# A change to a kernel

A Trainium2 kernel in raw Bass. Each change is traced through the code before it is run; then its result is given, and at the end why.

## The inputs

From the reference program:

~~~python
kernel_name = 'mk_dlrm_tower_d1_rec_r8_0800b3'
~~~

The reference program's inputs, by name, type and shape:

~~~text
r_dense_t: float32 [512, 256]
ids: int32 [512, 26]
tbl_0: float32 [1250, 64]
tbl_1: float32 [12500, 64]
tbl_2: float32 [12500, 64]
tbl_3: float32 [1250, 64]
tbl_4: float32 [1000, 64]
tbl_5: float32 [1000, 64]
tbl_6: float32 [12500, 64]
tbl_7: float32 [1250, 64]
tbl_8: float32 [1250, 64]
tbl_9: float32 [1250, 64]
tbl_10: float32 [1000, 64]
tbl_11: float32 [12500, 64]
tbl_12: float32 [1000, 64]
tbl_13: float32 [1000, 64]
tbl_14: float32 [1000, 64]
tbl_15: float32 [125000, 64]
tbl_16: float32 [1250, 64]
tbl_17: float32 [125000, 64]
tbl_18: float32 [1250, 64]
tbl_19: float32 [125000, 64]
tbl_20: float32 [12500, 64]
tbl_21: float32 [12500, 64]
tbl_22: float32 [1000, 64]
tbl_23: float32 [1000, 64]
tbl_24: float32 [12500, 64]
tbl_25: float32 [1000, 64]
W_top1: float32 [768, 512]
b_top1: float32 [512]
W_top2: float32 [512, 256]
b_top2: float32 [256]
W_top3: float32 [256, 1]
L0_rec_Wd: float32 [128, 256]
L0_rec_gd: float32 [128]
L0_rec_bd: float32 [128]
L0_rec_Ws: float32 [128, 64]
L0_rec_gs: float32 [128]
L0_rec_bs: float32 [128]
L0_rec_Wsi: float32 [32, 26]
L0_rec_gsi: float32 [32]
L0_rec_bsi: float32 [32]
L0_rec_Wl: float32 [512, 528]
L0_rec_gl: float32 [512]
L0_rec_bl: float32 [512]
~~~

## The kernel

This version passes the check below. Parts that the changes do not touch are left out, as marked.

~~~python
import numpy as np
import concourse.bass as bass
from concourse import mybir
from contextlib import ExitStack
BATCH = 512
N_SP = 26
D_SP = 64
E = 128
PROJ = 32
D_DENSE = 256
MAXD = 512
DIMS = 384
H1, H2 = 512, 256
EPS = 1e-5
P = 128
WAKE = 8
TILES = BATCH // P
HALF = P // 2
GROUPS = HALF * N_SP // P
CHUNKS = 4
EX = HALF // CHUNKS
SLOTS = 2 * EX // 4
COLS = EX * PROJ
LAST_OF = [((EX * (m + 1)) * N_SP - 1) // P for m in range(CHUNKS)]
PAIRS = [list(range(0 if m == 0 else LAST_OF[m - 1] + 1, LAST_OF[m] + 1)) for m in range(CHUNKS)]
NEEDS = [list(range(EX * m * N_SP // P, LAST_OF[m] + 1)) for m in range(CHUNKS)]
FIRST_EX = [P * g // N_SP for g in range(GROUPS)]
SPAN = max((P * g + P - 1) // N_SP - FIRST_EX[g] + 1 for g in range(GROUPS))
PAIR_CHUNKS = PROJ // 2 * PROJ // P
EXTRA = 2 + 2 * PROJ
GRAM = 2 + PROJ
DUP = PROJ // 2
ZB = 2 + (GRAM + DUP) * PROJ
def feature_pairs():
    k = 1 + np.arange(PAIR_CHUNKS)[:, None, None] * 4 + np.arange(4)[None, :, None]
    first = np.broadcast_to(np.arange(PROJ)[None, None, :], (PAIR_CHUNKS, 4, PROJ))
    return first.reshape(PAIR_CHUNKS, P), ((first + k) % PROJ).reshape(PAIR_CHUNKS, P), \
        np.broadcast_to(k, first.shape).reshape(PAIR_CHUNKS, P)
def example_order():
    order = np.zeros(P, np.int64)
    for b in range(P):
        half, m, i = b // HALF, b % HALF // EX, b % EX
        order[32 * (i % 4) + SLOTS * m + (EX // 4) * half + i // 4] = b
    return order
def dlrm_tower(nc, table, ids, first, setup_a, setup_b, w_pairs, w_dense_token, w_top1, w_top1_dense, w_top2, dense, w_dense, out):
    F32, I32 = mybir.dt.float32, mybir.dt.int32
    ALU, ACT, AX = mybir.AluOpType, mybir.ActivationFunctionType, mybir.AxisListType
    HT = H1 // P
    ctx = ExitStack()
    with ctx:
        def sb(name, shape, dt=F32):
            return ctx.enter_context(nc.sbuf_tensor(name, shape, dt))
        def bank(name, cols=512):
            return ctx.enter_context(nc.psum_tensor(name, [P, cols], F32))
        def sem(name):
            return ctx.enter_context(nc.semaphore(name))
# ... lines 57 to 59 left out
        F = sb("first_sb", [P, first.shape[1]])
        A = sb("setup_a_sb", [P, setup_a.shape[1]])
        B = sb("setup_b_sb", [P, setup_b.shape[1]])
        f_at, a_at, b_at = [0], [0], [0]
        def part(of, at, n):
            at[0] += n
            return of[:, at[0] - n:at[0]]
# ... lines 67 to 104 left out
        w1_d = sb("w1_d", [P, 2, H1])
        w2 = sb("w2", [P, HT, H2])
        bias1 = sb("bias1", [P, HT])
        bias_row = sb("bias_row", [1, H1])
        dn = sb("dn", [P, 2, BATCH])
# ... lines 110 to 112 left out
        x_std = sb("x_std", [P, BATCH])
        h1_dense = sb("h1_dense", [P, HT, BATCH])
        rows_t = sb("rows_t", [P, 4, P])
        prod = sb("prod", [P, 4, 2, D_SP])
# ... lines 117 to 124 left out
        tok = sb("tok", [P, 2, 2 * EX, GRAM])
        grams = sb("grams", [P, GRAM, CHUNKS * SLOTS])
        zb = sb("zb", [P, ZB])
        zp = sb("zp", [P, PAIR_CHUNKS * P])
        zt = sb("zt", [P, PAIR_CHUNKS + 1, P])
        zc_loop = sb("zc", [P, 4, P])
        zc_last = sb("zc_last", [P, 4, P])
        z_sq = sb("z_sq", [P, 4, P])
        z_sum = sb("z_sum", [P, P])
        z_std = sb("z_std", [P, P])
        z_inv = sb("z_inv", [P, P])
        h1_pre = sb("h1_pre", [P, HT, P])
        h1 = sb("h1", [P, HT, P])
        h2 = sb("h2", [P, H2 // P, P])
        y_sb = sb("y_sb", [1, BATCH])
        p_rt = bank("p_rt")
        p_q = bank("p_q")
        p_mix = bank("p_mix")
        p_y = bank("p_y", 1024)
        p_g = bank("p_g")
        p_a = bank("p_a")
        p_b = bank("p_b")
        def sems(*names):
            return [ctx.enter_context(nc.semaphore(name)) for name in names]
        ids_in, first_in, a_in, b_in, wp_in, w1_in, w1_d_in, w2_in, wd_in, dn_in = sems(
# ... lines 150 to 154 left out
        wsi_ready, wsc_ready, quad_ready, wd_ready, proj_ready, bs_ready, select_ready, x_ready = sems(
            "wsi_ready", "wsc_ready", "quad_ready", "wd_ready", "proj_ready", "bs_ready", "select_ready", "x_ready")
        dense_done, dense_out, pair_means, extra_mean, pairs_ready, wf_ready, bias_ready, top_ready = sems(
            "dense_done", "dense_out", "pair_means", "extra_mean", "pairs_ready", "wf_ready", "bias_ready", "top_ready")
        bias_out, bias_turned, share_ready = sems("bias_out", "bias_turned", "share_ready")
        gathered = sems(*[f"gathered{m}" for m in range(CHUNKS)])
        rt_done, rt_out, q_done, prod_done, q_red, q_rooted, q_inverted, rows_scaled, mix_done, mix_out = sems(
            "rt_done", "rt_out", "q_done", "prod_done", "q_red", "q_rooted", "q_inverted", "rows_scaled",
# ... lines 163 to 165 left out
        z_turned, zb_made, zt_done, zt_out, zc_done, zc_out, z_squared, z_summed, zvar_done, z_rooted = sems(
            "z_turned", "zb_made", "zt_done", "zt_out", "zc_done", "zc_out", "z_squared", "z_summed", "zvar_done",
            "z_rooted")
        z_inverted, h1_done, h1_scaled, h1_summed, h1_out, h2_done, h2_out, out_done, out_put, stored = sems(
            "z_inverted", "h1_done", "h1_scaled", "h1_summed", "h1_out", "h2_done", "h2_out", "out_done", "out_put",
            "stored")
        block = ctx.enter_context(nc.Block())
        def back(t, m, k):
            return (t, m - k) if k <= m else (t - 1, m - k + CHUNKS)
        def real(t, m=0):
            return not isinstance(t, int) or 0 <= t < TILES
        def n(t, m=0):
            return CHUNKS * t + m + 1
        def free_after(eng, sem, count):
            if not isinstance(count, int) or count > 0:
                eng.wait_ge(sem, count)
        def places(t):
            last = isinstance(t, int) and t == TILES - 1
            return (p_mix, p_rt, zc_last) if last else (p_a, p_b, zc_loop)
        def chunk_cols(g, m):
            lo = max(FIRST_EX[g], EX * m)
            hi = min((P * g + P - 1) // N_SP, EX * m + EX - 1) + 1
            return (lo - EX * m) * PROJ, (hi - EX * m) * PROJ, lo - FIRST_EX[g], hi - FIRST_EX[g]
        @block.sync
        def _(sp):
            sp.dma_start(ids_sb[:, :, :], ids).then_inc(ids_in, 16)
            sp.dma_start(F[:, :], first).then_inc(first_in, 16)
            sp.dma_start(wd[:, :, :], w_dense).then_inc(wd_in, 16)
            sp.dma_start(dn[:, :, :], dense).then_inc(dn_in, 16)
            sp.dma_start(A[:, :], setup_a).then_inc(a_in, 16)
            sp.dma_start(w1_d[:, :, :], w_top1_dense).then_inc(w1_d_in, 16)
# ... lines 197 to 200 left out
            for k in range(3):
                sp.dma_start(w1[:, k, :], w_top1[:, k, :]).then_inc(w1_in, 16)
            for k in range(HT // 2):
                sp.dma_start(w2[:, 2 * k:2 * k + 2, :], w_top2[:, 2 * k:2 * k + 2, :]).then_inc(w2_in, 16)
            sp.wait_ge(out_put, TILES)
# ... lines 206 to 208 left out
        def _(pool):
            pool.wait_ge(ids_in, 16)
            pool.tensor_tensor(idx[:, :, :], ids_sb[:, 0:TILES, :],
                               ids_sb[:, TILES:TILES + 1, :].broadcast_to([P, TILES, 2 * GROUPS]), ALU.add)\
                .then_inc(idx_made, 1)
            pool.wait_ge(idx_made, 1)
            for t in range(TILES):
                for m in range(CHUNKS):
                    if t:
                        pool.wait_ge(mix_done, n(t - 1, min(m + 1, CHUNKS - 1)))
                    for g in PAIRS[m]:
                        for half in range(2):
                            c = half * GROUPS + g
                            pool.indirect_dma_start(
                                out=rows[:, g, half, :], out_offset=None, in_=table,
# ... lines 224 to 226 left out
        def _(pe):
# ... lines 228 to 231 left out
            pe.matmul(p_rt[:, 0:P], centre, ws2, start=True, stop=True)
            pe.matmul(p_rt[:, P:2 * P], ws2, centre, start=True, stop=True).then_inc(ws_centred, 1)
            pe.wait_ge(wsi_ready, 1)
            pe.matmul(p_q[D_SP:D_SP + 1, 0:PROJ], ones[0:N_SP, 0:1], wsi_c[:, :], start=True, stop=True)\
# ... lines 236 to 238 left out
            for k in range(2):
                mm = pe.matmul(p_a[:, :], wd[:, k, :], dn[:, k, :], start=(k == 0), stop=(k == 1))
            mm.then_inc(x_proj, 1)
            pe.wait_ge(wsc_ready, 1)
            pe.matmul(p_mix[:, 0:P], wsc[:, :], wsc[:, :], start=True, stop=True).then_inc(ws_ws, 1)
            pe.wait_ge(x_squared, 1)
            pe.matmul(p_b[:, :], ones[:, :], x_sq[:, :], start=True, stop=True).then_inc(x_var, 1)
            def dense_share(h):
                at = {0: p_y[:, 0:BATCH], 1: p_y[:, BATCH:2 * BATCH], 2: p_g[:, :], 3: p_b[:, :]}[h]
                pe.wait_ge(w1_d_in, 16)
                if h == 3:
                    pe.wait_ge(x_rooted, 1)
                for k in range(2):
                    mm = pe.matmul(at, w1_d[:, k, h * P:(h + 1) * P], dn[:, k, :], start=(k == 0), stop=(k == 1))
                mm.then_inc(dense_done, 1)
            def extra_weights(chunks):
                pe.wait_ge(select_ready, 1)
                pe.wait_ge(bias_ready, 1)
                pe.wait_ge(wp_in, 32)
                for c in chunks:
                    pe.matmul(p_b[0:EXTRA, :], m_sel[:, c, :], wp[:, c, :], start=(c == 0), stop=False)
                if PAIR_CHUNKS - 1 in chunks:
                    pe.matmul(p_b[0:EXTRA, :], m_x[:, :], wx[:, :], start=False, stop=True).then_inc(extra_done, 1)
            def top_bias():
                pe.wait_ge(dense_out, HT)
                pe.wait_ge(b_in, 16)
                pe.wait_ge(w1_in, 48)
                for k in range(3):
                    mm = pe.matmul(p_b[0:1, :], bl[:, k:k + 1], w1[:, k, :], start=(k == 0), stop=(k == 2))
                mm.then_inc(bias_done, 1)
            def turn_bias():
                pe.wait_ge(bias_out, 1)
                for h in range(HT):
                    mm = pe.matmul(p_b[:, h * P:(h + 1) * P], bias_row[:, h * P:(h + 1) * P], ones[0:1, :],
                                   start=True, stop=True)
                mm.then_inc(bias_turned, 1)
            def transpose_rows(t, m):
                pe.wait_ge(gathered[m], 32 * len(PAIRS[m]) * (t + 1))
                for i, g in enumerate(PAIRS[m]):
                    mm = pe.transpose(p_rt[:, i * P:(i + 1) * P],
                                      rows[:, g, :, :].rearrange("p h d -> p (h d)"), ident)
                mm.then_inc(rt_done, 1)
            def quad_rows(t, m):
                pe.wait_ge(rt_out, n(t, m))
                for i in range(len(PAIRS[m])):
                    mm = pe.matmul(p_q[:, i * P:(i + 1) * P], rows_t[:, i, :], quad[:, :], start=True, stop=True)
                mm.then_inc(q_done, 1)
            def mix_tables(t, m):
                pe.wait_ge(rows_scaled, n(t, m))
                for i, g in enumerate(NEEDS[m]):
                    lo, hi, j0, j1 = chunk_cols(g, m)
                    mm = pe.matmul(p_mix[:, lo:hi], rows[:, g, :, :].rearrange("p h d -> p (h d)"),
                                   proj[:, g, j0:j1, :], start=(i == 0), stop=(i == len(NEEDS[m]) - 1),
                                   skip_group_check=True)
                mm.then_inc(mix_done, 1)
            def widen(t, m):
                for half in range(2):
                    pe.wait_ge(mix_out, 2 * n(t, m) - 1 + half)
                    free_after(pe, tok_made, 2 * n(t, m) - 3 + half)
                    pe.matmul(p_y[:, half * COLS:(half + 1) * COLS], ws_g[:, :],
                              mix[:, half, :, :].rearrange("p b q -> p (b q)"), start=True, stop=True)\
                        .then_inc(y_done, 1)
            def token_products(t, m):
                pe.wait_ge(tok_made, 2 * n(t, m))
                pe.wait_ge(x_put, n(t, m))
                free_after(pe, gram_out, n(t, m) - 1)
                for b in range(2 * EX):
                    j, s = b % 4, (EX // 4) * (b // EX) + b % EX // 4
                    mm = pe.matmul(p_g[32 * j:32 * j + 32, s * GRAM:(s + 1) * GRAM], tok[:, m % 2, b, 2:GRAM],
                                   tok[:, m % 2, b, :], start=True, stop=True)
                mm.then_inc(gram_done, 1)
            def turn_features(t):
                to, to_b, _ = places(t)
                pe.wait_ge(zb_made, t + 1)
                if to is p_a:
                    free_after(pe, out_put, t)
                pe.transpose(to_b[0:EXTRA, 0:P], zb[:, 0:EXTRA], ident)
                pe.matmul(to_b[0:1, 0:P], ones[:, 0:1], xt[:, bass.ds(t * P, P)], start=True, stop=True)
                for c in range(PAIR_CHUNKS):
                    mm = pe.transpose(to[:, c * P:(c + 1) * P], zp[:, c * P:(c + 1) * P], ident)
                mm.then_inc(zt_done, 1)
            def interact(t, blocks=range(4)):
                to, _, _ = places(t)
                pe.wait_ge(zt_out, t + 1)
                for o in blocks:
                    for c in range(PAIR_CHUNKS):
                        pe.matmul(to[:, o * P:(o + 1) * P], wp[:, c, o * P:(o + 1) * P], zt[:, c, :],
                                  start=(c == 0), stop=False)
                    mm = pe.matmul(to[:, o * P:(o + 1) * P], wf[:, o * P:(o + 1) * P],
                                   zt[0:EXTRA, PAIR_CHUNKS, :], start=False, stop=True)
                if 3 in blocks:
                    mm.then_inc(zc_done, 1)
            def feature_variance(t):
                _, to_b, _ = places(t)
                pe.wait_ge(z_summed, t + 1)
                pe.matmul(to_b[:, 0:P], ones[:, :], z_sum[:, :], start=True, stop=True).then_inc(zvar_done, 1)
            def top1(t, blocks=range(HT)):
                to, _, zc = places(t)
                pe.wait_ge(zc_out, t + 1)
                for h in blocks:
                    for k in range(3):
                        mm = pe.matmul(to[:, h * P:(h + 1) * P], w1[:, k, h * P:(h + 1) * P], zc[:, k, :],
                                       start=(k == 0), stop=(k == 2))
                if HT - 1 in blocks:
                    mm.then_inc(h1_done, 1)
            def top2(t):
                _, to_b, _ = places(t)
                pe.wait_ge(h1_out, t + 1)
                for o in range(H2 // P):
                    for k in range(HT):
                        mm = pe.matmul(to_b[:, o * P:(o + 1) * P], w2[:, k, o * P:(o + 1) * P], h1[:, k, :],
                                       start=(k == 0), stop=(k == HT - 1))
                mm.then_inc(h2_done, 1)
            def top3(t):
                to, _, _ = places(t)
                pe.wait_ge(h2_out, t + 1)
                for k in range(H2 // P):
                    mm = pe.matmul(to[0:1, 0:P], w3[:, k:k + 1], h2[:, k, :], start=(k == 0), stop=(k == 1))
                mm.then_inc(out_done, 1)
            def step(t, m):
                before, third = back(t, m, 1), back(t, m, 3)
                if real(t):
                    transpose_rows(t, m)
                if m == 0 and isinstance(t, int) and t == 0:
                    dense_share(2)
                if m == 1 and real(t - 2):
                    feature_variance(t - 2)
                if real(*before):
                    mix_tables(*before)
                if m == 0 and real(t - 2):
                    interact(t - 2)
                if m == 2 and real(t - 2):
                    top2(t - 2)
                if real(t):
                    quad_rows(t, m)
                if m == 3 and real(t - 1):
                    turn_features(t - 1)
                if real(*third):
                    token_products(*third)
                if m == 1 and real(t - 2):
                    top1(t - 2)
                if m == 2 and real(t - 2):
                    top3(t - 2)
                if real(*before):
                    widen(*before)
            dense_share(0)
            pe.wait_ge(a_in, 16)
            pe.wait_ge(quad_ready, 1)
            pe.wait_ge(bs_ready, 1)
            pe.wait_ge(proj_ready, 1)
            dense_share(1)
            step(0, 0)
            dense_share(3)
            pe.wait_ge(dense_out, 2)
            step(0, 1)
            top_bias()
            pe.wait_ge(proj_ready, 2)
            step(0, 2)
            turn_bias()
            extra_weights([0, 1])
            step(0, 3)
            extra_weights([2, 3])
            step(1, 0)
            step(1, 1)
            step(1, 2)
            pe.wait_ge(x_ready, TILES)
            pe.wait_ge(wf_ready, 1)
            step(1, 3)
            pe.wait_ge(pairs_ready, PAIR_CHUNKS)
            pe.wait_ge(top_ready, 3)
            pe.wait_ge(w2_in, 32)
            with pe.Fori(2, TILES) as t:
                for m in range(CHUNKS):
                    step(t, m)
            t, u = TILES - 1, TILES - 2
            token_products(t, 1)
            mix_tables(t, 3)
            interact(u, [0])
            widen(t, 3)
            token_products(t, 2)
            interact(u, [1, 2])
            token_products(t, 3)
            interact(u, [3])
            turn_features(t)
            feature_variance(u)
            top1(u, [0, 1])
            interact(t)
            top1(u, [2, 3])
            top1(t, [0, 1])
            feature_variance(t)
            top1(t, [2, 3])
            top2(u)
            top3(u)
            top2(t)
            top3(t)
        @block.scalar
        def _(act):
            act.wait_ge(first_in, 16)
            act.activation(q_std[:, 0, 0:1], eps, ACT.Sqrt)
            act.wait_ge(x_proj, 1)
            act.activation(x_sq[:, :], p_a[:, :], ACT.Square, scale=float(E) ** -0.5).then_inc(x_squared, 1)
            act.wait_ge(x_var, 1)
            act.activation(x_std[:, :], p_b[:, :], ACT.Sqrt, bias=eps).then_inc(x_rooted, 1)
            def rows_out(t, m):
                act.wait_ge(rt_done, n(t, m))
                w = len(PAIRS[m]) * P
                act.activation(rows_t[:, 0:len(PAIRS[m]), :], p_rt[:, 0:w], ACT.Copy).then_inc(rt_out, 1)
            def mix_move(t, m):
                act.wait_ge(mix_done, n(t, m))
                for half in range(2):
                    act.activation(mix[0:D_SP, half, :, :].rearrange("p b q -> p (b q)"),
                                   p_mix[half * D_SP:(half + 1) * D_SP, :], ACT.Copy).then_inc(mix_out, 1)
            def row_root(t, m):
                act.wait_ge(q_red, n(t, m))
                k = len(PAIRS[m])
                act.activation(q_std[:, 0:k, :], q_var[:, 0:k, :], ACT.Sqrt, bias=eps).then_inc(q_rooted, 1)
            def gram_move(t, m):
                if m == 0:
                    free_after(act, zb_made, t)
                act.wait_ge(gram_done, n(t, m))
                act.activation(grams[:, :, m * SLOTS:(m + 1) * SLOTS].rearrange("p c s -> p s c"),
                               p_g[:, 0:SLOTS * GRAM].rearrange("p (s c) -> p s c", c=GRAM),
                               ACT.Copy).then_inc(gram_out, 1)
            def put_dense_token(t, m):
                if isinstance(t, int):
                    act.wait_ge(x_ready, t + 1)
                src = xt[:, bass.ds(t * P, P)].rearrange("p (j s) -> p s j", j=4)[:, m * SLOTS:(m + 1) * SLOTS, :]
                act.activation(tok[:, m % 2, :, 0].rearrange("p (s j) -> p s j", j=4), src, ACT.Copy)\
                    .then_inc(x_put, 1)
            def square(t, m):
                for half in range(2):
                    act.wait_ge(y_done, 2 * n(t, m) - 1 + half)
                    act.activation(sq[:, half * COLS:(half + 1) * COLS], p_y[:, half * COLS:(half + 1) * COLS],
                                   ACT.Square, scale=float(PROJ) ** -0.5).then_inc(y_squared, 1)
            def token_root(t, m):
                act.wait_ge(y_red, 2 * n(t, m))
                act.activation(y_std[:, :], y_var[:, :], ACT.Sqrt, bias=eps).then_inc(y_rooted, 1)
            def dense_move(h):
                act.wait_ge(dense_done, h + 1)
                at = {0: p_y[:, 0:BATCH], 1: p_y[:, BATCH:2 * BATCH], 2: p_g[:, :], 3: p_b[:, :]}[h]
                act.activation(h1_dense[:, h, :], at, ACT.Copy).then_inc(dense_out, 1)
            def centre_extra():
                act.wait_ge(extra_mean, 1)
                act.activation(wf[:, :], p_b[0:EXTRA, :], ACT.Identity, bias=less_mean_x).then_inc(wf_ready, 1)
            def scale_pairs(c):
                act.wait_ge(pair_means, 1)
                act.wait_ge(extra_done, 1)
                act.activation(wp[:, c, :], wp[:, c, :], ACT.Identity, bias=less_mean[:, c:c + 1],
                               scale=aa[:, c:c + 1]).then_inc(pairs_ready, 1)
            def bias_move():
                act.wait_ge(bias_done, 1)
                act.activation(bias_row[:, :], p_b[0:1, :], ACT.Copy).then_inc(bias_out, 1)
            def add_bias(h):
                act.wait_ge(bias_ready, 1)
                act.activation(h1_dense[:, h, :], h1_dense[:, h, :], ACT.Identity, bias=bias1[:, h:h + 1])\
                    .then_inc(share_ready, 1)
            def scale_top(k):
                act.wait_ge(bias_done, 1)
                act.activation(w1[:, k, :], w1[:, k, :], ACT.Copy, scale=gl[:, k:k + 1]).then_inc(top_ready, 1)
            def features_out(t):
                to, to_b, _ = places(t)
                act.wait_ge(zt_done, t + 1)
                act.activation(zt[:, 0:PAIR_CHUNKS, :], to[:, :], ACT.Copy)
                act.activation(zt[0:EXTRA, PAIR_CHUNKS, :], to_b[0:EXTRA, 0:P], ACT.Copy).then_inc(zt_out, 1)
            def interactions_out(t):
                to, _, zc = places(t)
                act.wait_ge(zc_done, t + 1)
                act.activation(zc[:, :, :], to[:, :], ACT.Copy).then_inc(zc_out, 1)
                act.wait_ge(zc_out, t + 1)
                act.activation(z_sq[:, :, :], zc[:, :, :], ACT.Square, scale=float(MAXD) ** -0.5).then_inc(z_squared, 1)
            def feature_root(t):
                _, to_b, _ = places(t)
                act.wait_ge(zvar_done, t + 1)
                act.activation(z_std[:, :], to_b[:, 0:P], ACT.Sqrt, bias=eps).then_inc(z_rooted, 1)
            def relu1(t):
                act.wait_ge(h1_summed, t + 1)
                act.activation(h1[:, :, :], h1_pre[:, :, :], ACT.Relu).then_inc(h1_out, 1)
            def relu2(t):
                _, to_b, _ = places(t)
                act.wait_ge(h2_done, t + 1)
                for o in range(H2 // P):
                    i = act.activation(h2[:, o, :], to_b[:, o * P:(o + 1) * P], ACT.Relu, bias=b2[:, o:o + 1])
                i.then_inc(h2_out, 1)
            def outputs(t):
                to, _, _ = places(t)
                act.wait_ge(out_done, t + 1)
                act.activation(y_sb[:, bass.ds(t * P, P)], to[0:1, 0:P], ACT.Copy).then_inc(out_put, 1)
            def step(t, m, early=None, between=None):
                before, second, third = (back(t, m, k) for k in (1, 2, 3))
                if real(t):
                    rows_out(t, m)
                if m == 0 and isinstance(t, int) and t == 0:
                    dense_move(2)
                if m == 1 and real(t - 2):
                    feature_root(t - 2)
                if real(*second):
                    token_root(*second)
                if real(*before):
                    mix_move(*before)
                if m == 0 and real(t - 2):
                    interactions_out(t - 2)
                if m == 2 and real(t - 2):
                    relu2(t - 2)
                if m == 3 and real(t - 1):
                    features_out(t - 1)
                if early:
                    early()
                if real(t):
                    row_root(t, m)
                if real(*third):
                    gram_move(*third)
                if m == 2 and real(t - 2):
                    outputs(t - 2)
                if between:
                    between()
                if real(*before):
                    put_dense_token(*before)
                    square(*before)
                if m == 1 and real(t - 2):
                    relu1(t - 2)
            dense_move(0)
            dense_move(1)
            step(0, 0)
            step(0, 1, lambda: dense_move(3))
            bias_move()
            step(0, 2, lambda: scale_top(0), lambda: scale_top(1))
            step(0, 3, lambda: scale_top(2), lambda: add_bias(0))
            step(1, 0, lambda: scale_pairs(0), lambda: scale_pairs(1))
            step(1, 1, lambda: centre_extra(), lambda: scale_pairs(2))
            step(1, 2, lambda: scale_pairs(3), lambda: add_bias(1))
            step(1, 3, lambda: add_bias(2), lambda: add_bias(3))
            with act.Fori(2, TILES) as t:
                for m in range(CHUNKS):
                    step(t, m)
            t, u = TILES - 1, TILES - 2
            token_root(t, 2)
            mix_move(t, 3)
            gram_move(t, 1)
            put_dense_token(t, 3)
            square(t, 3)
            gram_move(t, 2)
            token_root(t, 3)
            gram_move(t, 3)
            interactions_out(u)
            features_out(t)
            feature_root(u)
            interactions_out(t)
            relu1(u)
            feature_root(t)
            relu2(u)
            outputs(u)
            relu1(t)
            relu2(t)
            outputs(t)
        @block.vector
        def _(dve):
            steps = [0]
            def done(i):
                steps[0] += 1
                i.then_inc(dve_step, 1)
                dve.wait_ge(dve_step, steps[0])
            dve.memset(ones[:, :], 1.0).then_inc(ones_made, 1)
            dve.memset(tok[:, :, :, 1], 1.0)
            dve.memset(zb[:, 0:1], 0.0)
            done(dve.memset(zb[:, 1:2], 1.0))
            dve.wait_ge(first_in, 16)
            mean_t, mean_r = small[0:N_SP, 0:1], small[:, 8:8 + GROUPS]
            done(dve.tensor_reduce(mean_t, wsi_t, AX.X, ALU.add))
            done(dve.tensor_scalar(mean_t, mean_t, 1.0 / PROJ, None, ALU.mult))
            dve.tensor_scalar(wsi_c[:, :], wsi_t, mean_t, None, ALU.subtract).then_inc(wsi_ready, 1)
            dve.wait_ge(wd_in, 16)
            mean_d = small[:, 24:26]
            done(dve.tensor_reduce(mean_d, wd[:, :, :], AX.X, ALU.add))
            done(dve.tensor_scalar(mean_d, mean_d, 1.0 / E, None, ALU.mult))
            dve.tensor_tensor(wd[:, :, :], wd[:, :, :], mean_d.unsqueeze(2).broadcast_to([P, 2, E]),
                              ALU.subtract).then_inc(wd_ready, 1)
            dve.wait_ge(ws_centred, 1)
            dve.tensor_copy(wsc[:, :], p_rt[:, 0:P]).then_inc(wsc_ready, 1)
            dve.wait_ge(a_in, 16)
            dve.tensor_tensor(ws_g[0:D_SP, :], p_rt[0:D_SP, P:2 * P], gs_row[0:D_SP, :], ALU.mult)
            done(dve.tensor_reduce(mean_r, wsi_rows, AX.X, ALU.add))
            done(dve.tensor_scalar(mean_r, mean_r, 1.0 / PROJ, None, ALU.mult))
            done(dve.tensor_tensor(wsi_rows, wsi_rows, mean_r.unsqueeze(2).broadcast_to([P, GROUPS, PROJ]),
                                   ALU.subtract))
            def make_proj(g0, g1):
                wide = [P, g1 - g0, SPAN, PROJ]
                dve.tensor_tensor(proj[:, g0:g1, :, :], wsi_rows[:, g0:g1, :].unsqueeze(2).broadcast_to(wide),
                                  own[:, g0:g1, :].unsqueeze(3).broadcast_to(wide), ALU.mult).then_inc(proj_ready, 1)
            make_proj(0, LAST_OF[0] + 1)
            dve.wait_ge(ws_ws, 1)
            dve.tensor_tensor(quad[:, :], p_mix[:, 0:P], same_half, ALU.mult).then_inc(quad_ready, 1)
            dve.tensor_copy(ws_g[D_SP:D_SP + 1, :], bs_row)
            dve.wait_ge(col_sums, 1)
# ... lines 632 to 634 left out
            i.then_inc(bs_ready, 1)
            def dense_token(t):
                at = slice(t * P, (t + 1) * P)
                dve.wait_ge(x_rooted, 1)
                done(dve.reciprocal(xt[:, at], x_std[:, at]))
                done(dve.tensor_tensor(xt[:, at], xt[:, at], p_a[:, at], ALU.mult))
                dve.tensor_scalar(xt[:, at], xt[:, at], gd, bd, ALU.mult, ALU.add).then_inc(x_ready, 1)
            def selectors():
# ... lines 643 to 653 left out
                dve.scalar_tensor_tensor(out=m_x[:, :], in0=hot_x[:, 1, :], scalar=gb_x[:, 1:2], in1=m_x[:, :],
                                         op0=ALU.mult, op1=ALU.add).then_inc(select_ready, 1)
            def pair_sums(chunks):
                dve.wait_ge(wp_in, 32)
                for c in chunks:
                    i = dve.tensor_reduce(row_sum[:, c:c + 1], wp[:, c, :], AX.X, ALU.add)
                if PAIR_CHUNKS - 1 in chunks:
                    done(i)
                    dve.scalar_tensor_tensor(out=less_mean, in0=row_sum, scalar=-1.0 / MAXD, in1=aa, op0=ALU.mult,
                                             op1=ALU.mult).then_inc(pair_means, 1)
            def extra_sums():
                dve.wait_ge(extra_done, 1)
                done(dve.tensor_reduce(row_sum_x, p_b[0:EXTRA, :], AX.X, ALU.add))
                dve.tensor_scalar(less_mean_x, row_sum_x, -1.0 / MAXD, None, ALU.mult).then_inc(extra_mean, 1)
            def finish_bias():
                dve.wait_ge(bias_turned, 1)
                dve.tensor_tensor(bias1[:, :], p_b[:, :].rearrange("p (h c) -> p h c", c=P)[:, :, 0], b1, ALU.add)\
                    .then_inc(bias_ready, 1)
# ... lines 672 to 684 left out
            def token_variance(t, m):
                for half in range(2):
                    dve.wait_ge(y_squared, 2 * n(t, m) - 1 + half)
                    dve.tensor_reduce(y_var[:, half * EX:(half + 1) * EX],
                                      sq[:, half * COLS:(half + 1) * COLS].rearrange("p (b q) -> p b q", q=PROJ),
                                      AX.X, ALU.add).then_inc(y_red, 1)
            def make_tokens(t, m):
                dve.wait_ge(y_rooted, n(t, m))
                dve.reciprocal(y_inv[:, :], y_std[:, :]).then_inc(y_inverted, 1)
                dve.wait_ge(y_inverted, n(t, m))
                free_after(dve, gram_done, n(t, m) - 2)
                for half in range(2):
                    b = slice(half * EX, (half + 1) * EX)
                    dve.tensor_tensor(tok[:, m % 2, b, 2:GRAM],
                                      p_y[:, half * COLS:(half + 1) * COLS].rearrange("p (b q) -> p b q", q=PROJ),
                                      y_inv[:, b].unsqueeze(2).broadcast_to([P, EX, PROJ]), ALU.mult)\
                        .then_inc(tok_made, 1)
            def features(t):
                dve.wait_ge(gram_out, n(t, CHUNKS - 1))
                free_after(dve, zt_done, t)
                dve.transpose(zb[:, 2:2 + GRAM * PROJ], grams[:, :, :].rearrange("p c s -> p (c s)"))\
                    .then_inc(z_turned, 1)
                dve.wait_ge(z_turned, 2 * t + 1)
                at = 2 + GRAM * PROJ
                dve.tensor_copy(zb[:, at:at + DUP * PROJ], zb[:, 2 + 2 * PROJ:2 + (2 + DUP) * PROJ])\
                    .then_inc(z_turned, 1)
                dve.wait_ge(z_turned, 2 * t + 2)
                base = zb[:, EXTRA + PROJ:EXTRA + PROJ + 1]
                diagonals = bass.AP(base.tensor, base.offset, [base.ap[0], [PROJ, PROJ // 2], [PROJ + 1, PROJ]])
                dve.tensor_copy(zp[:, :].rearrange("p (k q) -> p k q", q=PROJ), diagonals).then_inc(zb_made, 1)
            def sum_squares(t):
                dve.wait_ge(z_squared, t + 1)
                dve.tensor_reduce(z_sum[:, :], z_sq[:, :, :].rearrange("p o b -> p b o"), AX.X, ALU.add)\
                    .then_inc(z_summed, 1)
            def invert_deviation(t):
                dve.wait_ge(z_rooted, t + 1)
                dve.reciprocal(z_inv[:, :], z_std[:, :]).then_inc(z_inverted, 1)
            def first_layer(t):
                to, _, _ = places(t)
                dve.wait_ge(z_inverted, t + 1)
                dve.wait_ge(h1_done, t + 1)
                free_after(dve, h1_out, t)
                dve.tensor_tensor(h1_pre[:, :, :], to[:, :].rearrange("p (h b) -> p h b", h=HT),
                                  z_inv[:, :].unsqueeze(1).broadcast_to([P, HT, P]), ALU.mult).then_inc(h1_scaled, 1)
                dve.wait_ge(h1_scaled, t + 1)
                dve.tensor_tensor(h1_pre[:, :, :], h1_pre[:, :, :], h1_dense[:, :, bass.ds(t * P, P)], ALU.add)\
                    .then_inc(h1_summed, 1)
            def step(t, m, between=None):
                before, second = (back(t, m, k) for k in (1, 2))
                if real(*second):
                    make_tokens(*second)
                if m == 1 and real(t - 2):
                    invert_deviation(t - 2)
                if real(t):
                    scale_rows(t, m)
                if m == 0 and real(t - 2):
                    sum_squares(t - 2)
                if m == 1 and real(t - 2):
                    first_layer(t - 2)
                if m == 2 and real(t - 1):
                    features(t - 1)
                if between:
                    between()
                if real(*before):
                    token_variance(*before)
            dve.wait_ge(b_in, 16)
            selectors()
            dense_token(0)
            dense_token(1)
            step(0, 0)
            dense_token(2)
            step(0, 1, lambda: make_proj(LAST_OF[0] + 1, GROUPS))
            pair_sums([0, 1])
            step(0, 2, lambda: finish_bias())
            pair_sums([2, 3])
            step(0, 3, lambda: dense_token(3))
            step(1, 0, lambda: extra_sums())
            for m in range(1, CHUNKS):
                step(1, m)
            dve.wait_ge(share_ready, HT)
            with dve.Fori(2, TILES) as t:
                for m in range(CHUNKS):
                    step(t, m)
            t, u = TILES - 1, TILES - 2
            make_tokens(t, 2)
            token_variance(t, 3)
            make_tokens(t, 3)
            features(t)
            sum_squares(u)
            invert_deviation(u)
            sum_squares(t)
            first_layer(u)
            invert_deviation(t)
            first_layer(t)
def kernel(**inputs):
    import concourse.bacc as bacc
    from concourse.bass_utils import run_bass_kernel_spmd
    x = {k: np.asarray(v) for k, v in inputs.items()}
    tables = [x[f"tbl_{k}"] for k in range(N_SP)]
    table = np.concatenate(tables, axis=0)
    starts = np.cumsum([0] + [t.shape[0] for t in tables[:-1]]).astype(np.int32)
    def cols(*parts):
        out = []
        for p in parts:
            p = np.asarray(p, np.float32).reshape(p.shape[0], -1)
            out.append(np.concatenate([p, np.zeros((P - p.shape[0], p.shape[1]), np.float32)]))
        return np.ascontiguousarray(np.concatenate(out, axis=1))
    def halves(v, k):
        return v.reshape(k, P).T
    flat = np.arange(GROUPS * P).reshape(GROUPS, P)
    of_table, of_example = flat % N_SP, flat // N_SP
    offsets = np.tile(starts[of_table].T, (1, 2))
    ids = x["ids"].reshape(TILES, 2 * GROUPS, P).transpose(2, 0, 1)
    ids = np.ascontiguousarray(np.concatenate([ids, offsets[:, None, :]], axis=1)).astype(np.int32)
    wsi, ws = x["L0_rec_Wsi"], x["L0_rec_Ws"]
    eye = np.eye(P, dtype=np.float32)
    half_of = np.arange(P) // D_SP
    own = (of_example.T[:, :, None] == np.array(FIRST_EX)[None, :, None] + np.arange(SPAN)).astype(np.float32)
    first_in = cols(eye - np.float32(1 / P), np.concatenate([ws, ws], axis=1), wsi.T,
                    np.full((P, 1), EPS, np.float32))
    setup_a = cols(eye, (half_of[:, None] == half_of) / np.float32(E), np.broadcast_to(x["L0_rec_gs"], (P, E)),
                   wsi.T[of_table.T], own, np.broadcast_to(x["L0_rec_bs"], (P, E)))
    first, second, k = feature_pairs()
# ... lines 808 to 838 left out
    args = [nc.dram_tensor(k, v.shape, mybir.dt.from_np(v.dtype), kind="ExternalInput").ap()
            for k, v in arrays.items()]
    out = nc.dram_tensor("out_y", (1, BATCH), mybir.dt.float32, kind="ExternalOutput").ap()
# ... lines 842 to 848 left out
~~~

## The check

Each version is built for the chip and then run in the instruction-level simulator with its race detector on. The run must end, and the outputs must be finite and agree with the reference within bounds. A version can fail by a data race, a semaphore race, a deadlock, NaN or inf, wrong values, a read of memory that it has not written, or a refusal by the build. The simulator fills memory that was never written with NaN and refuses most reads of bytes that still belong to an earlier tile.

## Change 1, to the kernel above

~~~diff
--- before.py
+++ after.py
@@ -134,7 +134,8 @@
         z_std = sb("z_std", [P, P])
         z_inv = sb("z_inv", [P, P])
         h1_pre = sb("h1_pre", [P, HT, P])
-        h1 = sb("h1", [P, HT, P])
+        h1_loop = sb("h1", [P, HT, P])
+        h1_last = sb("h1_last", [P, HT, P])
         h2 = sb("h2", [P, H2 // P, P])
         y_sb = sb("y_sb", [1, BATCH])
         p_rt = bank("p_rt")
@@ -181,7 +182,7 @@
                 eng.wait_ge(sem, count)
         def places(t):
             last = isinstance(t, int) and t == TILES - 1
-            return (p_mix, p_rt, zc_last) if last else (p_a, p_b, zc_loop)
+            return (p_mix, p_rt, zc_last, h1_last) if last else (p_a, p_b, zc_loop, h1_loop)
         def chunk_cols(g, m):
             lo = max(FIRST_EX[g], EX * m)
             hi = min((P * g + P - 1) // N_SP, EX * m + EX - 1) + 1
@@ -308,8 +309,10 @@
                                    tok[:, m % 2, b, :], start=True, stop=True)
                 mm.then_inc(gram_done, 1)
             def turn_features(t):
-                to, to_b, _ = places(t)
+                to, to_b, _, _ = places(t)
                 pe.wait_ge(zb_made, t + 1)
+                if isinstance(t, int) and t == 0:
+                    pe.wait_ge(wf_ready, 1)
                 if to is p_a:
                     free_after(pe, out_put, t)
                 pe.transpose(to_b[0:EXTRA, 0:P], zb[:, 0:EXTRA], ident)
@@ -318,7 +321,7 @@
                     mm = pe.transpose(to[:, c * P:(c + 1) * P], zp[:, c * P:(c + 1) * P], ident)
                 mm.then_inc(zt_done, 1)
             def interact(t, blocks=range(4)):
-                to, _, _ = places(t)
+                to, _, _, _ = places(t)
                 pe.wait_ge(zt_out, t + 1)
                 for o in blocks:
                     for c in range(PAIR_CHUNKS):
@@ -329,11 +332,11 @@
                 if 3 in blocks:
                     mm.then_inc(zc_done, 1)
             def feature_variance(t):
-                _, to_b, _ = places(t)
+                _, to_b, _, _ = places(t)
                 pe.wait_ge(z_summed, t + 1)
                 pe.matmul(to_b[:, 0:P], ones[:, :], z_sum[:, :], start=True, stop=True).then_inc(zvar_done, 1)
             def top1(t, blocks=range(HT)):
-                to, _, zc = places(t)
+                to, _, zc, _ = places(t)
                 pe.wait_ge(zc_out, t + 1)
                 for h in blocks:
                     for k in range(3):
@@ -341,16 +344,17 @@
                                        start=(k == 0), stop=(k == 2))
                 if HT - 1 in blocks:
                     mm.then_inc(h1_done, 1)
-            def top2(t):
-                _, to_b, _ = places(t)
+            def top2(t, blocks=range(H2 // P)):
+                _, to_b, _, h1 = places(t)
                 pe.wait_ge(h1_out, t + 1)
-                for o in range(H2 // P):
+                for o in blocks:
                     for k in range(HT):
                         mm = pe.matmul(to_b[:, o * P:(o + 1) * P], w2[:, k, o * P:(o + 1) * P], h1[:, k, :],
                                        start=(k == 0), stop=(k == HT - 1))
-                mm.then_inc(h2_done, 1)
+                if H2 // P - 1 in blocks:
+                    mm.then_inc(h2_done, 1)
             def top3(t):
-                to, _, _ = places(t)
+                to, _, _, _ = places(t)
                 pe.wait_ge(h2_out, t + 1)
                 for k in range(H2 // P):
                     mm = pe.matmul(to[0:1, 0:P], w3[:, k:k + 1], h2[:, k, :], start=(k == 0), stop=(k == 1))
@@ -395,14 +399,14 @@
             pe.wait_ge(proj_ready, 2)
             step(0, 2)
             turn_bias()
-            extra_weights([0, 1])
             step(0, 3)
-            extra_weights([2, 3])
+            extra_weights([0])
             step(1, 0)
+            extra_weights([1, 2])
             step(1, 1)
+            extra_weights([3])
             step(1, 2)
             pe.wait_ge(x_ready, TILES)
-            pe.wait_ge(wf_ready, 1)
             step(1, 3)
             pe.wait_ge(pairs_ready, PAIR_CHUNKS)
             pe.wait_ge(top_ready, 3)
@@ -416,18 +420,17 @@
             interact(u, [0])
             widen(t, 3)
             token_products(t, 2)
-            interact(u, [1, 2])
+            interact(u, [1, 2, 3])
             token_products(t, 3)
-            interact(u, [3])
+            feature_variance(u)
+            top1(u)
             turn_features(t)
-            feature_variance(u)
-            top1(u, [0, 1])
             interact(t)
-            top1(u, [2, 3])
+            top2(u, [0])
             top1(t, [0, 1])
             feature_variance(t)
             top1(t, [2, 3])
-            top2(u)
+            top2(u, [1])
             top3(u)
             top2(t)
             top3(t)
@@ -496,31 +499,32 @@
                 act.wait_ge(bias_done, 1)
                 act.activation(w1[:, k, :], w1[:, k, :], ACT.Copy, scale=gl[:, k:k + 1]).then_inc(top_ready, 1)
             def features_out(t):
-                to, to_b, _ = places(t)
+                to, to_b, _, _ = places(t)
                 act.wait_ge(zt_done, t + 1)
                 act.activation(zt[:, 0:PAIR_CHUNKS, :], to[:, :], ACT.Copy)
                 act.activation(zt[0:EXTRA, PAIR_CHUNKS, :], to_b[0:EXTRA, 0:P], ACT.Copy).then_inc(zt_out, 1)
             def interactions_out(t):
-                to, _, zc = places(t)
+                to, _, zc, _ = places(t)
                 act.wait_ge(zc_done, t + 1)
                 act.activation(zc[:, :, :], to[:, :], ACT.Copy).then_inc(zc_out, 1)
                 act.wait_ge(zc_out, t + 1)
                 act.activation(z_sq[:, :, :], zc[:, :, :], ACT.Square, scale=float(MAXD) ** -0.5).then_inc(z_squared, 1)
             def feature_root(t):
-                _, to_b, _ = places(t)
+                _, to_b, _, _ = places(t)
                 act.wait_ge(zvar_done, t + 1)
                 act.activation(z_std[:, :], to_b[:, 0:P], ACT.Sqrt, bias=eps).then_inc(z_rooted, 1)
             def relu1(t):
+                _, _, _, h1 = places(t)
                 act.wait_ge(h1_summed, t + 1)
                 act.activation(h1[:, :, :], h1_pre[:, :, :], ACT.Relu).then_inc(h1_out, 1)
             def relu2(t):
-                _, to_b, _ = places(t)
+                _, to_b, _, _ = places(t)
                 act.wait_ge(h2_done, t + 1)
                 for o in range(H2 // P):
                     i = act.activation(h2[:, o, :], to_b[:, o * P:(o + 1) * P], ACT.Relu, bias=b2[:, o:o + 1])
                 i.then_inc(h2_out, 1)
             def outputs(t):
-                to, _, _ = places(t)
+                to, _, _, _ = places(t)
                 act.wait_ge(out_done, t + 1)
                 act.activation(y_sb[:, bass.ds(t * P, P)], to[0:1, 0:P], ACT.Copy).then_inc(out_put, 1)
             def step(t, m, early=None, between=None):
@@ -563,10 +567,10 @@
             bias_move()
             step(0, 2, lambda: scale_top(0), lambda: scale_top(1))
             step(0, 3, lambda: scale_top(2), lambda: add_bias(0))
-            step(1, 0, lambda: scale_pairs(0), lambda: scale_pairs(1))
-            step(1, 1, lambda: centre_extra(), lambda: scale_pairs(2))
-            step(1, 2, lambda: scale_pairs(3), lambda: add_bias(1))
-            step(1, 3, lambda: add_bias(2), lambda: add_bias(3))
+            step(1, 0, lambda: add_bias(1), lambda: add_bias(2))
+            step(1, 1, lambda: add_bias(3), None)
+            step(1, 2, lambda: scale_pairs(0), lambda: scale_pairs(1))
+            step(1, 3, lambda: centre_extra(), lambda: [scale_pairs(2), scale_pairs(3)])
             with act.Fori(2, TILES) as t:
                 for m in range(CHUNKS):
                     step(t, m)
@@ -578,16 +582,16 @@
             square(t, 3)
             gram_move(t, 2)
             token_root(t, 3)
+            interactions_out(u)
             gram_move(t, 3)
-            interactions_out(u)
+            feature_root(u)
             features_out(t)
-            feature_root(u)
+            relu1(u)
             interactions_out(t)
-            relu1(u)
             feature_root(t)
             relu2(u)
+            relu1(t)
             outputs(u)
-            relu1(t)
             relu2(t)
             outputs(t)
         @block.vector
@@ -720,7 +724,7 @@
                 dve.wait_ge(z_rooted, t + 1)
                 dve.reciprocal(z_inv[:, :], z_std[:, :]).then_inc(z_inverted, 1)
             def first_layer(t):
-                to, _, _ = places(t)
+                to, _, _, _ = places(t)
                 dve.wait_ge(z_inverted, t + 1)
                 dve.wait_ge(h1_done, t + 1)
                 free_after(dve, h1_out, t)
@@ -752,15 +756,15 @@
             dense_token(0)
             dense_token(1)
             step(0, 0)
-            dense_token(2)
-            step(0, 1, lambda: make_proj(LAST_OF[0] + 1, GROUPS))
-            pair_sums([0, 1])
+            make_proj(LAST_OF[0] + 1, GROUPS)
+            step(0, 1, lambda: pair_sums([0]))
             step(0, 2, lambda: finish_bias())
-            pair_sums([2, 3])
-            step(0, 3, lambda: dense_token(3))
-            step(1, 0, lambda: extra_sums())
-            for m in range(1, CHUNKS):
-                step(1, m)
+            pair_sums([1])
+            step(0, 3, lambda: pair_sums([2, 3]))
+            step(1, 0, lambda: dense_token(2))
+            step(1, 1, lambda: dense_token(3))
+            step(1, 2, lambda: extra_sums())
+            step(1, 3)
             dve.wait_ge(share_ready, HT)
             with dve.Fori(2, TILES) as t:
                 for m in range(CHUNKS):
@@ -769,11 +773,11 @@
             make_tokens(t, 2)
             token_variance(t, 3)
             make_tokens(t, 3)
+            sum_squares(u)
             features(t)
-            sum_squares(u)
             invert_deviation(u)
+            first_layer(u)
             sum_squares(t)
-            first_layer(u)
             invert_deviation(t)
             first_layer(t)
 def kernel(**inputs):
~~~

### Trace

1. The hunks in order.
   - Buffers: `h1` is split into `h1_loop` and `h1_last`, each [P, 4, 128] F32, 2 KiB more per partition. `places` returns four items.
   - `turn_features`: adds `pe.wait_ge(wf_ready, 1)` for integer t == 0. It writes p_a and p_b for that t.
   - `interact`, `feature_variance`, `top1`, `top3`: unpacking only. `top2` takes `blocks` and increments h2_done only with block 1.
   - PE prologue: `extra_weights` (bank p_b) becomes [0] after step(0,3), [1,2] after step(1,0), [3] after step(1,1). The wf_ready wait before step(1,3) goes.
   - PE tail: interact(u), feature_variance(u), top1(u) are moved ahead of turn_features(t); top2(u) is split.
   - ACT helpers: unpacking; `relu1` takes h1 from places.
   - ACT prologue: add_bias(1..3) move to step(1,0) and step(1,1); scale_pairs(0,1) to step(1,2); `centre_extra` becomes `early` of step(1,3), and scale_pairs(2,3) its `between`.
   - ACT tail and DVE tail are reordered.
   - DVE prologue: dense_token(2), dense_token(3) move to step(1,0), step(1,1); make_proj precedes step(0,1); pair_sums is spread out; extra_sums moves to step(1,2).

2. The new names. `top2` reads h1 from `places(t)` and `relu1` writes h1 from the same call, so t = 0..2 use h1_loop and t = 3 uses h1_last. Each is written before `h1_out` is incremented, and `top2` waits `h1_out, t + 1`. Every printed caller that unpacks `places` now takes four items. The growth is 2 KiB; the full total cannot be formed because allocation lines are left out.

3. Does p_a outlive the later dense_token(2) and dense_token(3)? Both read `p_a[:, at]`. The next writer of p_a is `turn_features(0)` in PE step(1,3), behind the retained `pe.wait_ge(x_ready, TILES)`. DVE gives the fourth x_ready in step(1,1). In ACT, `put_dense_token` waits x_ready only for integer t: in the prologue values 1 and 2 for t = 0 and 1, available after dense_token(0) and dense_token(1). The loop's put_dense_token for later tiles follows features_out(0), whose zt_done lies behind x_ready 4. The order is covered.

4. Does p_b hold the extra-weight group undisturbed? The group opens at c = 0 after `bias_ready`, which `finish_bias` gives after reading p_b. Steps (1,0) and (1,1) of PE touch p_rt, p_mix, p_q, p_g and p_y only, since every `real(t - 2)` is false. The group closes in extra_weights([3]), giving extra_done = 1. DVE's extra_sums reads p_b behind `extra_done`, and centre_extra reads it behind `extra_mean`. These reads are ordered after the group. The next p_b writer is turn_features(0), now behind wf_ready.

5. wp: the matmuls and pair_sums read it; `scale_pairs` overwrites it after both `pair_means` and `extra_done`. pair_means comes from DVE step(0,3), where pair_sums([2,3]) contains chunk 3. The three earlier row_sum writes precede it on DVE, and each waits only `wp_in, 32`. The explicit `done(i)` waits on dve_step, incremented by the chunk 3 reduction. Earlier chunks are separated by many instructions with waits. Nothing open here.

6. make_proj(LAST_OF[0] + 1, GROUPS) writes other g columns of proj than the first call. PE waits `proj_ready, 2` before step(0,2). In step(0,1), mix_tables(0,0) reads NEEDS[0], which ends at LAST_OF[0]. The columns are disjoint.

7. Can the prologue advance to step(1,3)? finish_bias in DVE step(0,2) waits bias_turned; PE gives it after step(0,2), and bias_out comes from ACT before ACT step(0,2). PE extra_weights([0]) then finds bias_ready. add_bias(0) to add_bias(3) need only bias_ready. In ACT step(1,2), scale_pairs(0) waits extra_done, which PE issues before PE step(1,2). In DVE step(1,2), features(0) waits gram_out 4, given by gram_move(0,3) in ACT step(1,2), since back(1,2,3) = (0,3). Then extra_sums waits extra_done and gives extra_mean. The printed lines let this section run.

8. PE step(1,3): transpose_rows(1,3), mix_tables(1,2), quad_rows(1,3), then `if m == 3 and real(t - 1): turn_features(t - 1)`, that is turn_features(0). After `pe.wait_ge(zb_made, 1)`, the test `isinstance(t, int) and t == 0` is true, so PE waits wf_ready ≥ 1. Only after that come the transposes and `mm.then_inc(zt_done, 1)`.

9. Who raises wf_ready? The printed increment is `act.activation(wf[:, :], ... bias=less_mean_x).then_inc(wf_ready, 1)` in `centre_extra`, now called once, by `step(1, 3, lambda: centre_extra(), ...)`. Where does `early` stand in ACT's step? The body reads: rows_out(1,3), token_root(1,1), mix_move(1,2), then
   `if m == 3 and real(t - 1): features_out(t - 1)`
   and only then `if early: early()`. So features_out(0) is issued first, with `act.wait_ge(zt_done, t + 1)`, zt_done ≥ 1.

10. Can anything else lift zt_done? Its only printed increment is in turn_features, and its first execution is turn_features(0). PE holds at wf_ready = 0, before that increment. ACT holds at zt_done = 0, before centre_extra. The Trainium skill's big-picture page says each engine has its own instruction stream and synchronises only through semaphores, so ACT does not reach centre_extra past a pending wait. The cycle is closed: PE waits wf_ready from ACT, ACT waits zt_done from PE.

11. In the kernel before the change, centre_extra was in step(1,1), where m = 1 skips features_out, so wf_ready could rise two steps before PE needed it. DVE's values do not help: extra_mean is already available, but centre_extra has not been issued.

12. The tail, briefly. interact(u) finishes reading zt on PE before turn_features(t) gives zt_done, so features_out(t) may overwrite it. z_sum is rewritten only after invert_deviation(u), which follows z_rooted from feature_root(u). h1_pre for t waits `h1_out, 3`. top2(u) writes p_b after h1_out, behind relu1(u), itself behind feature_root(u) on ACT. No printed fault arises, and none of this is reached.

13. Weighing. scale_rows, selectors and the full buffer list are partly or wholly unseen; the cycle depends on none of them. No race was found ahead of it. The circular wait lies in unrolled code with integer t and holds on every schedule. The forecast is a deadlock at step(1,3), PE on wf_ready and ACT on zt_done.

Verdict before the run: it deadlocks (chance of passing: 2 in 100).

### Result

The version deadlocked.

~~~text
DeadlockException: Deadlock detected!
simulate(): machine quiescent with 27 timeline(s) still parked — deadlock:
  core 0 I-1515: parked on SemWait { wait: SyncWait { sync_type: semaphore, id: 167, ant_name: Some("zt_done"), wait_mode: sem_ge_imm, wait_value: Some(1), wait_reg: None }, receive_overhead_ns: 8 }
  core 0 I-1965: parked on SemWait { wait: SyncWait { sync_type: semaphore, id: 151, ant_name: Some("q_rooted"), wait_mode: sem_ge_imm, wait_value: Some(8), wait_reg: None }, receive_overhead_ns: 7 }
  core 0 I-281: parked on SemWait { wait: SyncWait { sync_type: semaphore, id: 154, ant_name: Some("mix_done"), wait_mode: sem_ge_imm, wait_value: Some(8), wait_reg: None }, receive_overhead_ns: 8 }
  core 0 I-68: parked on SemWait { wait: SyncWait { sync_type: semaphore, id: 183, ant_name: Some("out_put"), wait_mode: sem_ge_imm, wait_value: Some(4), wait_reg: None }, receive_overhead_ns: 0 }
[cut]
~~~

## Trying a fix

Steps 8 to 10 found this fault. `zt_done` wanting 1 is ACT in features_out(0); `q_rooted` wanting 8 is DVE awaiting row_root(1,3), behind it. The message is cut before any `wf_ready` line. With extra_sums left in DVE's step(1,2), the repair must issue centre_extra before ACT's features_out(0), yet after gram_move(0,3).

~~~diff
--- before.py
+++ after.py
@@ -570,6 +570,6 @@
             step(1, 0, lambda: add_bias(1), lambda: add_bias(2))
             step(1, 1, lambda: add_bias(3), None)
-            step(1, 2, lambda: scale_pairs(0), lambda: scale_pairs(1))
-            step(1, 3, lambda: centre_extra(), lambda: [scale_pairs(2), scale_pairs(3)])
+            step(1, 2, lambda: scale_pairs(0), lambda: [scale_pairs(1), centre_extra()])
+            step(1, 3, None, lambda: [scale_pairs(2), scale_pairs(3)])
             with act.Fori(2, TILES) as t:
                 for m in range(CHUNKS):
~~~

In ACT step(1,2), `between` follows row_root(1,2) and gram_move(0,3), so DVE can pass scale_rows and features(0) and reach extra_sums; wf_ready then rises before features_out(0). As `early` it would block gram_out 4, which features(0) needs. The wait in turn_features(0) still protects p_b. The remaining risk is a tail race the deadlock hid; recounting the tail's waits shows none, so passing is likely. Chance of passing: 90 in 100.

The patched version passed the check.

The pass confirms that the cycle is gone and that the tail holds in the simulator; the patched version was not run on a chip. The patch cures the fault and keeps PE's later wait. ACT now waits for `extra_mean` before put_dense_token(1,1) and square(1,1). A separate `centre_extra()` call between ACT's step(1,2) and step(1,3) would leave these two ahead.

## Why change 1 failed

The deciding rule is the code's program order on each engine, with the Trainium skill's statement that engines synchronise only through semaphores and that ACT's queue is strict FIFO. Before the change, `centre_extra` stood in ACT's step(1,1), where `if m == 3 and real(t - 1)` issues no features_out, so nothing in front of it depended on PE's turn_features(0). By that rule a chip would hang too (not run).

The trace in hindsight. The forecast was right, and steps 8 to 10 decided it.

Two statements are false. Step 1 lists interact(u) among the calls moved ahead of turn_features(t), but all its blocks already stood there; only its block 3 moves, ahead of token_products(t, 3). Step 5 says "Earlier chunks are separated by many instructions with waits". Within `pair_sums([2, 3])`, the chunk 2 reduction is followed directly by the chunk 3 reduction, with no wait between. Only `done(i)` on chunk 3 stands before `less_mean` reads row_sum.

The patched version keeps step 5's pair_sums order and step 12's tail order; its pass settles those doubts for the simulator. No deciding step rested on left-out lines.

To carry over. When a wait or the call that raises its semaphore moves into a step, expand that step's body in issue order on every engine that takes part, and check that the raising call does not stand behind a wait for something that, directly or through another engine, the waiting engine gives only later.
